# A change to a kernel

A Trainium2 kernel in raw Bass. Each change is traced through the code before it is run; then its result is given, and at the end why.

## The inputs

The reference program's inputs, by name, type and shape:

~~~text
L0_attn_x: float32 [4, 256, 256]
L0_attn_Wq: float32 [256, 2048]
L0_attn_bq: float32 [2048]
L0_attn_Wk: float32 [256, 2048]
L0_attn_bk: float32 [2048]
L0_attn_Wv: float32 [256, 2048]
L0_attn_bv: float32 [2048]
L0_attn_Wo: float32 [2048, 256]
L0_attn_bo: float32 [256]
L0_ffn_gate_w: float32 [8, 256]
L0_ffn_shared_wg: float32 [352, 256]
L0_ffn_shared_wu: float32 [352, 256]
L0_ffn_shared_wd: float32 [256, 352]
L0_ffn_exp_wg: float32 [8, 176, 256]
L0_ffn_exp_wu: float32 [8, 176, 256]
L0_ffn_exp_wd: float32 [8, 256, 176]
L1_attn_qkv_w: float32 [3072, 256]
L1_attn_qkv_b: float32 [3072]
L1_attn_out_w: float32 [256, 2048]
L1_attn_out_b: float32 [256]
L1_attn_sinks: float32 [32]
L1_ffn_gate_w: float32 [16, 256]
L1_ffn_gate_b: float32 [16]
L1_ffn_w1: float32 [16, 176, 256]
L1_ffn_b1: float32 [16, 176]
L1_ffn_w2: float32 [16, 256, 176]
L1_ffn_b2: float32 [16, 256]
L1_ffn_w3: float32 [16, 176, 256]
L1_ffn_b3: float32 [16, 176]
L1_ffn_ws1: float32 [352, 256]
L1_ffn_bs1: float32 [352]
L1_ffn_ws2: float32 [256, 352]
L1_ffn_bs2: float32 [256]
L1_ffn_ws3: float32 [352, 256]
L1_ffn_bs3: float32 [352]
~~~

## The kernel

This version passes the check below. Parts that the changes do not touch are left out, as marked.

~~~python
import math
from contextlib import ExitStack
import concourse.bass as bass
import numpy as np
from concourse import mybir
F32 = mybir.dt.float32
F32R = mybir.dt.float32r
BF16 = mybir.dt.bfloat16
ALU = mybir.AluOpType
ACT = mybir.ActivationFunctionType
AX = mybir.AxisListType
P = 128
B, T, D = 4, 256, 256
TOK = B * T
NT = TOK // P
KD = D // P
HALF = TOK // 2
# ... lines 18 to 21 left out
E = (8, 16)
TOPK = (2, 6)
NJ = tuple(-(-(e + 2) * FF // P) for e in E)
# ... lines 25 to 30 left out
WQ, WKV, WOC, WFF, WQKV = 512, 1024, 1024, 896, 768
# ... lines 32 to 34 left out
UNITS = 8
N_Q0, N_KV0, N_OUT, N_QKV1 = 8, 8, 4, 8
AT_Q0 = 0
AT_KV0 = AT_Q0 + N_Q0
AT_OUT = (AT_KV0 + N_KV0, AT_KV0 + N_KV0 + N_OUT + NJ[0] + N_QKV1)
# ... lines 40 to 43 left out
def program(nc, x, wq0, wkv0, bq0, bk0, bv0, wo, bo, wff, b1, b3, b2, gates, gate_b,
            wqkv1, bqkv1, sinks, rope_cos, rope_sin, out):
    with ExitStack() as ctx:
# ... lines 47 to 49 left out
        def sem(name):
            if name not in sems:
                sems[name] = ctx.enter_context(nc.semaphore(name))
            return sems[name]
# ... lines 54 to 56 left out
        raw = sb("raw", [P, 2, 1024])
        w_hi = sb("w_hi", [P, 2, 1024], F32R)
        w_lo = sb("w_lo", [P, 2, 1024], F32R)
        qo = sb("qo", [P, 16 * TOK])
        cw_t = sb("cw_t", [P, TOK], F32R)
        ident = sb("ident", [P, P])
        ident_r = sb("ident_r", [P, P], F32R)
        ident_b = sb("ident_b", [P, P], BF16)
        mask_b = sb("mask_b", [P, 2 * P], BF16)
        zeros_b = sb("zeros_b", [P, HALF], BF16)
# ... lines 67 to 72 left out
        b2_f = sb("b2_f", [P, D])
        b2_hi = sb("b2_hi", [P, D], F32R)
        b2_st = sb("b2_st", [P, D], F32R)
        gate_f = sb("gate_f", [P, 2, KD * P])
        gate_hi = sb("gate_hi", [P, 2, KD * P], F32R)
        gate_lo = sb("gate_lo", [P, 2, KD * P], F32R)
# ... lines 79 to 83 left out
        stats = sb("stats", [P, NT, 6])
        mv = sb("mv", [P, NT, 2])
        std = sb("std", [P, NT])
        rstd = sb("rstd", [P, NT])
        lg = sb("lg", [P, NT, E[1]])
        val = sb("val", [P, NT, E[1] + 8])
        rep = sb("rep", [P, NT, E[1] + 8])
        top8 = sb("top8", [P, NT, 8])
        red = sb("red", [P, 4, NT])
        prob = sb("prob", [P, NT, E[1]])
        cw = sb("cw", [P, NT, E[1]])
        cw_s = sb("cw_s", [P, NT, P], F32R)
# ... lines 96 to 101 left out
        vp = sb("vp", [P, NT, 3 * DH1])
        def group(**tiles):
            with ExitStack() as some:
                return [some.enter_context(nc.sbuf_tensor(n, shape, dt)) for n, (shape, dt) in tiles.items()]
        kt0, v0, qs, prb1, pt1 = group(
            kt0=([P, 2, TOK], F32), v0=([P, NT, 2 * DH0], F32), qs=([P, 2, T], F32),
            prb1=([P, 2, 1, 3 * P], F32), pt1=([P, 2, 1, 3 * P], F32))
        kt1, qt1, prb2, pt2, qkb, ra, rb, qkr = group(
            kt1=([P, 2, TOK], F32), qt1=([P, 2, TOK], F32), prb2=([P, 2, 2, 3 * P], F32), pt2=([P, 2, 2, 3 * P], F32),
# ... lines 111 to 117 stand in the diff
        prb, pt = {1: prb1, 2: prb2}, {1: pt1, 2: pt2}
        ps = ctx.enter_context(nc.psum_tensor("ps", [P, 8, 512], F32))
        s_x, s_out = sem("x_in"), sem("out_written")
        s_first, s_small = sem("first_small_in"), sem("small_in")
        w_in = [sem("w_in0"), sem("w_in1")]
        w_half, w_split, w_used = sem("w_half"), sem("w_split"), sem("w_used")
# ... lines 124 to 128 left out
        def load_chunk(sp, src, n_static, n, slot, width):
            if n_static is None or n_static >= 2:
                sp.wait_ge(w_split, n - 1)
            sp.dma_start(raw[:, slot, 0:width], src).then_inc(w_in[slot], 16)
        def split_chunk(pool, n_static, n, pair, slot, width, hi_only=0):
            pool.wait_ge(w_in[slot], pair * 16 + 16)
            if n_static is None or n_static >= 2:
                wait_apart(pool, w_used, n - 1)
            nc.gpsimd.tensor_copy(w_hi[:, slot, 0:width], raw[:, slot, 0:width]).then_inc(w_half, 1)
            pool.wait_ge(w_half, n + 1)
            nc.gpsimd.tensor_tensor(w_lo[:, slot, 0:width - hi_only], raw[:, slot, 0:width - hi_only],
                                    w_hi[:, slot, 0:width - hi_only].bitcast(F32), ALU.subtract).then_inc(w_split, 1)
# ... lines 141 to 144 left out
        def proj(dst, slot, col, width, stride, half):
            for k in range(KD):
                c = col + k * stride
                last = mm3(dst, w_hi[:, slot, c:c + width], w_lo[:, slot, c:c + width],
                           xt_hi[:, k, half * HALF:(half + 1) * HALF],
                           xt_lo[:, k, half * HALF:(half + 1) * HALF], k == 0, k == KD - 1)
# ... lines 151 to 165 left out
        def _(sp):
# ... lines 167 to 204 left out
        def _(pool):
# ... lines 206 to 211 left out
            split_chunk(pool, 0, 0, 0, 0, WQ)
# ... lines 213 to 216 left out
            nc.gpsimd.tensor_tensor(gate_lo[:], gate_f[:], gate_hi[:].bitcast(F32), ALU.subtract).then_inc(sem("gates"), 1)
            split_chunk(pool, 1, 1, 0, 1, WQ)
            nc.gpsimd.memset(mask_f[:], 0.0).then_inc(masks, 1)
            pool.wait_ge(masks, 1)
            nc.gpsimd.affine_select(out=mask_f[:, 0:P], in_=mask_f[:, 0:P], compare_op=ALU.is_gt, fill=MASKED,
                                    base=0, pattern=[[1, P]], channel_multiplier=-1).then_inc(masks, 1)
            nc.gpsimd.affine_select(out=mask_f[:, P:2 * P], in_=mask_f[:, P:2 * P], compare_op=ALU.is_ge, fill=MASKED,
                                    base=0, pattern=[[-1, P]], channel_multiplier=1).then_inc(masks, 1)
            pool.wait_ge(masks, 3)
            nc.gpsimd.tensor_copy(mask_b[:], mask_f[:]).then_inc(sem("consts"), 1)
            nc.gpsimd.tensor_copy(ident_r[:], ident[:]).then_inc(sem("consts"), 1)
            nc.gpsimd.tensor_copy(ident_b[:], ident[:]).then_inc(sem("consts"), 1)
            nc.gpsimd.memset(zeros_b[:], 0.0).then_inc(sem("consts"), 1)
            nc.gpsimd.memset(vp[:], 0.0).then_inc(sem("consts"), 1)
            with pool.Fori(1, N_Q0 // 2) as i:
                for slot in (0, 1):
                    split_chunk(pool, None, i * 2 + slot, i, slot, WQ)
            def split_high(n, pair, slot, width):
                pool.wait_ge(w_in[slot], pair * 16 + 16)
                wait_apart(pool, w_used, n - 1)
                nc.gpsimd.tensor_copy(w_hi[:, slot, 0:width], raw[:, slot, 0:width]).then_inc(w_half, 1)
            def split_low(n, slot, width):
# ... lines 239 to 247 stand in the diff
                for v in range(UNITS):
                    b, hh = v // 2, v % 2
                    if not (first and v < 2):
# ... lines 251 to 254 left out
                    if v == 2:
                        split_high(g + (AT_KV0 + 1), half + AT_KV0 // 2 + (1 if par else 0), 1 - par, WKV)
                    if v == 3:
                        split_low(g + (AT_KV0 + 1), 1 - par, WKV)
            pool_i = [None]
            def groups_pool(body):
                body(0, 0, first=True)
                with pool.Fori(0, N_KV0 // 2 - 1) as i:
# ... lines 263 to 266 left out
                body(N_KV0 - 1, 1, last=True)
            groups_pool(heads0)
            def split_out(l):
                split_chunk(pool, None, AT_OUT[l] + 1, AT_OUT[l] // 2, 1, WOC)
                with pool.Fori(1, N_OUT // 2) as i:
                    for slot in (0, 1):
                        split_chunk(pool, None, i * 2 + (AT_OUT[l] + slot), i + AT_OUT[l] // 2, slot, WOC)
            def split_experts(l):
                def one(j, pair, slot, early=False):
                    n = j + AT_FF[l]
                    pool.wait_ge(w_in[slot], pair * 16 + (AT_FF[l] // 2 * 16 + 16))
                    if early:
                        wait_apart(pool, w_used, n - 1)
                    else:
                        wait_apart(pool, sem(f"wr{l}"), j * 2 - 2)
                    nc.gpsimd.tensor_copy(w_hi[:, slot, 0:DOWN], raw[:, slot, 0:DOWN]).then_inc(w_half, 1)
                    pool.wait_ge(w_half, n + 1)
                    nc.gpsimd.tensor_tensor(w_lo[:, slot, 0:SEL], raw[:, slot, 0:SEL],
                                            w_hi[:, slot, 0:SEL].bitcast(F32), ALU.subtract).then_inc(sem(f"up_split{l}"), 1)
                    if not early:
                        wait_apart(pool, w_used, n - 1)
                    nc.gpsimd.tensor_copy(w_hi[:, slot, DOWN:WFF], raw[:, slot, DOWN:WFF]).then_inc(sem(f"down_half{l}"), 1)
                    pool.wait_ge(sem(f"down_half{l}"), j + 1)
                    nc.gpsimd.tensor_tensor(w_lo[:, slot, DOWN:WFF], raw[:, slot, DOWN:WFF],
                                            w_hi[:, slot, DOWN:WFF].bitcast(F32), ALU.subtract).then_inc(w_split, 1)
# ... lines 292 to 329 left out
            nc.gpsimd.tensor_copy(w_hi[:, 0, WQKV:WOC], raw[:, 0, WQKV:WOC]).then_inc(w_rest, 1)
            pool.wait_ge(w_rest, 1)
            nc.gpsimd.tensor_tensor(w_lo[:, 0, WQKV:WOC], raw[:, 0, WQKV:WOC],
                                    w_hi[:, 0, WQKV:WOC].bitcast(F32), ALU.subtract).then_inc(w_rest, 1)
# ... lines 334 to 336 left out
        def _(pe):
            def transpose_norm(l):
                for t in range(NT):
                    pe.wait_ge(sem(f"xn{l}"), t + 1)
                    for k in range(KD):
# ... lines 342 to 345 left out
            def logits(l, half):
                for k in range(KD):
                    g = slice(k * P, (k + 1) * P)
                    r = slice(half * HALF, (half + 1) * HALF)
                    last = mm3(ps[:, LOGITS[l] + half, :], gate_hi[:, l, g], gate_lo[:, l, g],
                               xt_hi[:, k, r], xt_lo[:, k, r], k == 0, k == KD - 1)
# ... lines 352 to 363 left out
                        last = nc.tensor.transpose(ps[:, bank + hh, c * P:(c + 1) * P],
                                                   prb[parts][:, u % 2, hh, c * P:(c + 1) * P], ident[:])
                last.then_inc(sem(f"p_t{parts}"), 1)
# ... lines 367 to 373 stand in the diff
                            pe.wait_ge(w_rest, 2)
                        for r in range(4):
                            pe.wait_ge(sem(f"o_split{l}"), i * 8 + (slot * 4 + r + 1))
                            for m in range(KD):
                                c = r * D + m * P
# ... lines 379 to 405 stand in the diff
                    proj(ps[:, 4 if half == 0 else 7, :], slot, 0, P, P, half).then_inc(sem(f"g{l}"), 1)
                    if not first:
# ... lines 408 to 411 left out
                    nc.tensor.matmul(ps[:, 6, :], w_hi[:, slot, SEL:DOWN], cw_t[:, half * HALF:(half + 1) * HALF],
                                     start=True, stop=True).then_inc(sem(f"wr{l}"), 1)
                def down(j, slot, half, st, stop=False):
                    if half == 0:
                        pe.wait_ge(w_split, j + (AT_FF[l] + 1))
                    pe.wait_ge(sem(f"h_lo{l}"), st + 1)
                    for m in range(KD):
                        c = DOWN + m * P
                        last = mm3(ps[:, m + 2 * half, :], w_hi[:, slot, c:c + P], w_lo[:, slot, c:c + P],
                                   h_hi[:, half, :], h_lo[:, half, :], False, stop)
# ... lines 422 to 428 stand in the diff
                        jj = k // 2
                        up(i * 2 + jj, jj % 2, k % 2, st)
                        down(i * 2 + (k - 1) // 2, ((k - 1) // 2) % 2, (k - 1) % 2, st - 1)
                with pe.Fori(0, loops) as i:
# ... lines 433 to 437 left out
            def gate_and_back(l):
                for half in (0, 1):
                    pe.wait_ge(sem(f"prod{l}"), 2 * half + 2)
                    for t in range(4):
                        for m in range(KD):
                            c = (half * 4 + t) * P
                            last = nc.tensor.transpose(ps[:, 4 + half * 2 + t // 2, (t % 2) * D + m * P:(t % 2) * D + (m + 1) * P],
                                                       s_t[:, m, c:c + P], ident[:])
# ... lines 446 to 449 left out
            def queries(i, first):
                for slot in (0, 1):
                    pe.wait_ge(w_split, i * 2 + (slot + 1))
                    for cc in (0, 1):
                        for half in (0, 1):
# ... lines 455 to 459 left out
                            last.then_inc(w_used if (cc, half) == (1, 1) else sem(f"q0_ps{half}"), 1)
# ... lines 461 to 469 left out
            def keys0(g, par, hh, half, n, first=False):
                if not first:
                    pe.wait_ge(sem("k0"), g * 4 + n)
                proj(ps[:, 6, :], par, hh * KD * P, P, P, half).then_inc(sem("k0_ps"), 1)
            def values0(g, par, n, first=False):
# ... lines 475 to 477 left out
                proj_tok(ps[:, 7, T:2 * T], par, 4 * P, T, 2 * n + 1).then_inc(sem("v0_ps") if n < 3 else w_used, 1)
# ... lines 479 to 491 left out
            def heads_out0(g, v, first):
                b, hh = v % 8 // 2, v % 2
                pe.wait_ge(sem("pt1"), g * 8 + (v + 1))
                if not (first and v < 2):
                    pe.wait_ge(sem("o_evac1"), g * 8 + (v - 1))
# ... lines 497 to 502 left out
                                 start=False, stop=True).then_inc(sem("o_ps1"), 1)
            def transposed0(g, v, first):
# ... lines 505 to 514 stand in the diff
                    scores0(g, v, first)
                    if not (first and v < 2):
                        transposed0(g, v - 2, first)
# ... lines 518 to 523 left out
                    if v >= 5 and not last:
                        if v == 5:
                            pe.wait_ge(w_split, g + (AT_KV0 + 2))
# ... lines 527 to 531 left out
            g = N_KV0 - 1
            transposed0(g, 6, False)
            heads_out0(g, 5, False)
# ... lines 535 to 541 stand in the diff
            transpose_norm(1)
            def projected1(g, par, t, first=False):
                if not first:
                    pe.wait_ge(sem("qkv1"), g * 8 + t)
                proj_tok(ps[:, 7, 0:QKV1], par, 0, QKV1, t).then_inc(sem("qkv1_ps") if t < NT - 1 else w_used, 1)
            def transposed_qk(g, b):
                pe.wait_ge(sem("roped"), g * 8 + (2 * b + 2))
                for t in (2 * b, 2 * b + 1):
                    for c in range(3):
                        at = (c % 2) * T + (t % 2) * P
                        last = nc.tensor.transpose(ps[:, 4 + c // 2, at:at + P], qkr[:, t % 4, c * P:(c + 1) * P], ident[:])
                last.then_inc(sem("qk_t"), 1)
# ... lines 554 to 571 left out
                    pe.wait_ge(sem("pt2"), g * 8 + v)
# ... lines 573 to 575 left out
            def heads_out1(g, v, first):
                b = v % 8 // 2
                pe.wait_ge(sem("pt2"), g * 8 + (v + 1))
                if not (first and v < 1):
                    pe.wait_ge(sem("o_evac2"), g * 8 + v)
# ... lines 581 to 586 left out
            pe.wait_ge(w_split, AT_QKV1 + 1)
# ... lines 588 to 598 left out
            def heads1(g, par, first=False, last=False):
                for v in range(UNITS):
                    if v % 2 and not (last and v == 7):
                        if not (first and v < 3):
                            pe.wait_ge(sem("pt2"), g * 8 + (v - 2))
# ... lines 604 to 611 left out
                    elif not last:
                        if v == 4:
                            pe.wait_ge(w_split, g + (AT_QKV1 + 2))
                        projected1(g + 1, 1 - par, v - 4)
            groups(pe, heads1)
            g = N_QKV1 - 1
            transposed1(g, 6, False, 4)
            heads_out1(g, 5, False)
# ... lines 620 to 626 stand in the diff
        @block.scalar
        def _(act):
            def load_table(func):
                nc.scalar.activation(warm[:, 1:2], warm[:, 0:1], func)
            def norm(l):
                for half in (0, 1):
                    act.wait_ge(sem(f"mv{l}"), 4 * half + 4)
                    t = slice(4 * half, 4 * half + 4)
                    nc.scalar.activation(std[:, t], mv[:, t, 1], ACT.Sqrt, bias=eps_c[:], scale=1.0).then_inc(sem(f"std{l}"), 1)
                for half in (0, 1):
                    act.wait_ge(sem(f"xn_t{l}"), half + 1)
                    for k in range(KD):
                        nc.scalar.activation(xt_hi[:, k, half * HALF:(half + 1) * HALF], ps[:, k + 2 * half, :], ACT.Copy)\
                            .then_inc(sem(f"xt_hi{l}"), 1)
            def logits_out(l):
                for half in (0, 1):
                    act.wait_ge(sem(f"lg{l}"), half + 1)
                    nc.scalar.activation(lg_t[:, half * HALF:(half + 1) * HALF], ps[:, LOGITS[l] + half, :], ACT.Copy)\
                        .then_inc(sem(f"lg_t{l}"), 1)
            def token_logits(l, dst, func, done):
                act.wait_ge(sem(f"lg_tok{l}"), 2)
                for half in (0, 1):
                    nc.scalar.activation(dst[:, half * 4:half * 4 + 4, 0:E[l]],
                                         ps[:, LOGITS[l] + 2 + half, :].rearrange("p (t c) -> p t c", c=P)[:, :, 0:E[l]],
                                         func).then_inc(done, 1)
            def exps(g, u, parts, first):
# ... lines 653 to 655 left out
                for hh in range(parts):
                    bank = u % 2 if parts == 1 else (u % 2) * 2 + hh
                    for qt in (0, 1):
                        c = slice(0, P) if qt == 0 else slice(P, 3 * P)
# ... lines 660 to 665 left out
            def evac_transposed(g, u, parts, bank, first):
                act.wait_ge(sem(f"p_t{parts}"), g * 8 + (u + 1))
                if not (first and u < 2):
# ... lines 669 to 701 stand in the diff
                        act.wait_ge(sem(f"gu{l}"), st - 1)
                    wait_apart(act, sem(f"g{l}"), st + 1)
                    nc.scalar.activation(sg[:, half, :], ps[:, 4 if half == 0 else 7, :], ACT.Silu,
                                         bias=b1_c[l][:, bass.ds(j, 1)], scale=1.0).then_inc(sem(f"silu{l}"), 1)
                def high(j, half, st):
                    act.wait_ge(sem(f"gw{l}"), st + 1)
                    if not (isinstance(st, int) and st < 2):
                        if half:
                            act.wait_ge(w_used, j + AT_FF[l])
                        else:
                            act.wait_ge(sem(f"h_used{l}"), j)
                    nc.scalar.activation(h_hi[:, half, :], hw[:, half, :], ACT.Copy).then_inc(sem(f"h_hi{l}"), 1)
                def four(i, first):
                    for k in range(4):
# ... lines 716 to 718 left out
                        high(j, k % 2, st)
                four(0, True)
                steps = 2 * NJ[l]
                with act.Fori(1, steps // 4) as i:
                    four(i, False)
                for st in range(steps // 4 * 4, steps):
                    silu(st // 2, st % 2, st)
                    high(st // 2, st % 2, st)
                for half in (0, 1):
                    if half == 0:
                        act.wait_ge(sem(f"h_used{l}"), NJ[l])
                    else:
                        act.wait_ge(w_used, AT_FF[l] + NJ[l])
                    for m in range(KD):
# ... lines 733 to 736 left out
            def heads(l, i, r):
                if l == 0:
                    return qo[:].rearrange("p (b h t) -> p b h t", b=B, t=T)[:, :, bass.ds(i * 8 + r, 1), :]\
                        .rearrange("p b h t -> p b (h t)")
                return qo[:].rearrange("p (g n) -> p g n", n=TOK)[:, bass.ds(i * 8 + r, 1), :]\
                    .rearrange("p g (b t) -> p (g b) t", b=B)
            act.wait_ge(sem("eps"), 1)
            nc.scalar.activation(warm[:, 0:1], eps_c[:], ACT.Copy).then_inc(sem("warm"), 1)
# ... lines 745 to 748 left out
            def queries(i):
                for c in range(4):
                    act.wait_ge(sem("q0_ps0"), i * 4 + (c + 1))
                    nc.scalar.activation(q_view[:, 0:HALF, bass.ds(i * 4 + c, 1)].rearrange("p t c -> p (t c)"), ps[:, (c % 2) * 2, :],
# ... lines 753 to 762 left out
            with act.Fori(1, N_Q0 // 2) as i:
                queries(i)
            def keys0(g, hh, half, n):
                wait_apart(act, sem("k0_ps"), g * 4 + (n + 1))
                nc.scalar.activation(kt0[:, hh, half * HALF:(half + 1) * HALF], ps[:, 6, :], ACT.Identity,
# ... lines 768 to 770 left out
            def heads0(g, par, first=False, last=False):
                for v in range(UNITS):
                    if not (first and v < 2):
                        evac_transposed(g, v - 2, 1, 2 + v % 2, first)
                    exps(g, v, 1, first)
                    if v in (1, 3):
# ... lines 777 to 786 stand in the diff
            token_logits(1, lg, ACT.Copy, sem("lg"))
            load_table(ACT.Exp)
            def queries1(g, b):
                act.wait_ge(sem("qk_t"), g * 4 + (b + 1))
                nc.scalar.activation(qt1[:, :, b * T:(b + 1) * T], ps[:, 4, :].rearrange("p (c t) -> p c t", c=2), ACT.Copy)\
                    .then_inc(sem("qt1"), 1)
            queries1(0, 0)
            def heads1(g, par, first=False, last=False):
                for v in range(UNITS):
                    if v % 2 and not (last and v == 7):
                        queries1(g + 1 if v == 7 else g, (v + 1) // 2 % 4)
                    if not (first and v < 2):
                        evac_transposed(g, v - 2, 2, 4, first)
                    exps(g, v, 2, first)
# ... lines 801 to 810 stand in the diff
            def heads(l, i, r):
                if l == 0:
                    return qo[:].rearrange("p (b h t) -> p b h t", b=B, t=T)[:, :, bass.ds(i * 8 + r, 1), :]\
                        .rearrange("p b h t -> p b (h t)")
                return qo[:].rearrange("p (g n) -> p g n", n=TOK)[:, bass.ds(i * 8 + r, 1), :]\
                    .rearrange("p g (b t) -> p (g b) t", b=B)
# ... lines 817 to 824 left out
            def norm_apply(l, half):
                h = slice(half * 4, half * 4 + 4)
# ... lines 827 to 829 left out
                for t in range(half * 4, half * 4 + 4):
                    nc.vector.tensor_scalar(xn[:, t, :], xres[:, t, :], mv[:, t, 0:1], rstd[:, t:t + 1],
                                            ALU.subtract, ALU.mult).then_inc(sem(f"xn{l}"), 1)
            def norm_low(l, half):
                for k in range(KD):
                    h = slice(half * HALF, (half + 1) * HALF)
                    dve.wait_ge(sem(f"xt_hi{l}"), 2 * half + k + 1)
                    nc.vector.tensor_tensor(xt_lo[:, k, h], ps[:, k + 2 * half, :], xt_hi[:, k, h].bitcast(F32),
                                            ALU.subtract).then_inc(sem(f"xt{l}"), 1)
            routed = {0: 0, 1: 0}
            def step(l, ins):
                routed[l] += 1
                ins.then_inc(sem(f"route{l}"), 1)
            def settle(l):
                dve.wait_ge(sem(f"route{l}"), routed[l])
            def shift_logits():
                dve.wait_ge(sem("lg"), 2)
                step(1, nc.vector.tensor_reduce(red[:, 0, :], lg[:], AX.X, ALU.max))
                settle(1)
                nc.vector.tensor_tensor(lg[:], lg[:], red[:, 0, :].unsqueeze(2).to_broadcast([P, NT, E[1]]),
                                        ALU.subtract).then_inc(sem("shifted"), 1)
            def scores_of(l):
                e = E[l]
                sc = prob[:, :, 0:e]
                step(l, nc.vector.memset(val[:, :, e:e + 8], PAD))
                if l == 1:
                    dve.wait_ge(sem("prob1"), 1)
                    step(l, nc.vector.tensor_reduce(red[:, 1, :], sc, AX.X, ALU.add))
                    settle(l)
                    step(l, nc.vector.reciprocal(red[:, 2, :], red[:, 1, :]))
                    settle(l)
                    step(l, nc.vector.tensor_tensor(sc, sc, red[:, 2, :].unsqueeze(2).to_broadcast([P, NT, e]), ALU.mult))
                    settle(l)
                    step(l, nc.vector.tensor_tensor(val[:, :, 0:e], sc, gate_b_c[:].unsqueeze(1).to_broadcast([P, NT, e]), ALU.add))
                else:
                    dve.wait_ge(sem("prob0"), 2)
                    step(l, nc.vector.tensor_copy(val[:, :, 0:e], sc))
            def choose(l):
                e = E[l]
                settle(l)
                for t in range(NT):
                    step(l, nc.vector.max(top8[:, t, :], val[:, t, 0:e + 8]))
                settle(l)
                step(l, nc.vector.memset(top8[:, :, TOPK[l]:8], PAD))
                settle(l)
                for t in range(NT):
                    step(l, nc.vector.match_replace(rep[:, t, 0:e + 8], top8[:, t, :], val[:, t, 0:e + 8], CHOSEN))
# ... lines 877 to 884 stand in the diff
                settle(l)
                if l == 0:
                    step(l, nc.vector.tensor_reduce(red[:, 0, :], cw[:, :, 0:e], AX.X, ALU.add))
                    settle(l)
                    step(l, nc.vector.tensor_scalar(red[:, 1, :], red[:, 0, :], 1e-20, None, ALU.add))
                    settle(l)
                    step(l, nc.vector.reciprocal(red[:, 2, :], red[:, 1, :]))
                    settle(l)
                    step(l, nc.vector.tensor_tensor(cw[:, :, 0:e], cw[:, :, 0:e],
                                                    red[:, 2, :].unsqueeze(2).to_broadcast([P, NT, e]), ALU.mult))
                    settle(l)
                    step(l, nc.vector.tensor_scalar(cw[:, :, 0:e], cw[:, :, 0:e], ROUTE_SCALE0, None, ALU.mult))
                    settle(l)
                for q in (0, 2):
                    step(l, nc.vector.tensor_copy(cw_s[:, :, 32 * q:32 * q + e], cw[:, :, 0:e]))
                    step(l, nc.vector.memset(cw_s[:, :, 32 * q + e:32 * q + e + 1].bitcast(F32), 1.0))
                settle(l)
                for q in (1, 3):
                    step(l, nc.vector.tensor_tensor(cw_s[:, :, 32 * q:32 * q + e], cw[:, :, 0:e],
                                                    cw_s[:, :, 0:e].bitcast(F32), ALU.subtract))
                settle(l)
                nc.vector.memset(red[:, 3, 0:1], 0.0).then_inc(sem(f"cw{l}"), 1)
# ... lines 907 to 920 left out
            def normalised(g, u, parts):
# ... lines 922 to 930 left out
                for hh in range(parts):
                    for qt in (0, 1):
                        c = slice(0, P) if qt == 0 else slice(P, 3 * P)
# ... lines 934 to 946 stand in the diff
                    dve.wait_ge(sem(f"silu{l}"), st + 1)
                    dve.wait_ge(sem(f"u{l}"), st + 1)
                    nc.vector.scalar_tensor_tensor(hf[:, half, :], ps[:, 5, :], b3_c[l][:, bass.ds(j, 1)], sg[:, half, :],
                                                   ALU.add, ALU.mult).then_inc(sem(f"gu{l}"), 1)
                    dve.wait_ge(sem(f"gu{l}"), st + 1)
                    dve.wait_ge(sem(f"wr{l}"), st + 1)
                    if not first:
                        dve.wait_ge(sem(f"h_hi{l}"), st - 1)
                    nc.vector.tensor_tensor(hw[:, half, :], ps[:, 6, :], hf[:, half, :], ALU.mult).then_inc(sem(f"gw{l}"), 1)
                    dve.wait_ge(sem(f"h_hi{l}"), st + 1)
                    nc.vector.tensor_tensor(h_lo[:, half, :], hw[:, half, :], h_hi[:, half, :].bitcast(F32), ALU.subtract)\
                        .then_inc(sem(f"h_lo{l}"), 1)
                def four(i, first):
                    for k in range(4):
                        step((0 if first else i * 2) + k // 2, k % 2, k if first else i * 4 + k)
                four(0, True)
                steps = 2 * NJ[l]
                with dve.Fori(1, steps // 4) as i:
                    four(i, False)
                for st in range(steps // 4 * 4, steps):
                    step(st // 2, st % 2, st)
                for half in (0, 1):
                    for m in range(KD):
                        dve.wait_ge(sem(f"gate{l}"), 2 * half + m + 1)
                        h = slice(half * HALF, (half + 1) * HALF)
                        nc.vector.tensor_tensor(s_t[:, m, h], s_t[:, m, h],
# ... lines 973 to 987 left out
            def queries(i):
                for c in range(4):
                    if c % 2:
                        dve.wait_ge(w_used, i * 2 + (AT_Q0 + c // 2 + 1))
                    else:
                        dve.wait_ge(sem("q0_ps1"), i * 2 + (c // 2 + 1))
                    nc.vector.tensor_scalar(q_view[:, HALF:TOK, bass.ds(i * 4 + c, 1)].rearrange("p t c -> p (t c)"),
# ... lines 995 to 997 left out
                    if isinstance(i, int) and c:
                        (scores_of, choose, weigh)[c - 1](0)
            dve.wait_ge(s_first, 16 * NFIRST)
            queries(0)
# ... lines 1002 to 1011 stand in the diff
                else:
                    dve.wait_ge(w_used, g + (AT_KV0 + 1))
                nc.vector.tensor_copy(v0[:, 2 * n:2 * n + 2, :].rearrange("p a b -> p (a b)"), ps[:, 7, :]).then_inc(sem("v0"), 1)
            def results0(g, v):
# ... lines 1016 to 1018 left out
                nc.vector.tensor_scalar(qo[:, bass.ds(g_of * 2 * T + (b * H0 * T + hh * T), T)], ps[:, 4 + v % 2, 0:T],
                                        bv_c[:, bass.ds(g_of * 2 + hh, 1)], None, ALU.add).then_inc(sem("o_evac1"), 1)
            values0(0, 0)
            def heads0(g, par, first=False, last=False):
                for v in range(UNITS):
# ... lines 1024 to 1026 left out
                    if not (first and v < 3):
                        results0(g, v - 3)
                    if v in (0, 2, 4):
# ... lines 1030 to 1040 stand in the diff
            for half in (0, 1):
                norm_low(1, half)
            nc.vector.memset(kt1[64:P, 0, :], 0.0)
            nc.vector.memset(kt1[0:64, 1, :], 0.0)
            def tile1(g, t):
                N = g * 8 + t
                if t < NT - 1:
                    dve.wait_ge(sem("qkv1_ps"), g * 7 + (t + 1))
                else:
                    dve.wait_ge(w_used, g + (AT_QKV1 + 1))
# ... lines 1051 to 1058 left out
            def keys1(g, b):
                dve.wait_ge(sem("qk_t"), g * 4 + (b + 1))
                for a in (0, 1):
                    rows = slice(64 * a, 64 * a + 64)
                    nc.vector.tensor_copy(kt1[rows, a, b * T:(b + 1) * T], ps[rows, 5, 0:T]).then_inc(sem("kt1"), 1)
            def results1(g, v):
# ... lines 1065 to 1067 left out
                nc.vector.tensor_copy(qo[:, bass.ds(g_of * 2 * TOK + (pr * TOK + b * T), T)], ps[:, 6, 0:T])\
                    .then_inc(sem("o_evac2"), 1)
# ... lines 1070 to 1072 left out
            def heads1(g, par, first=False, last=False):
                for v in range(UNITS):
# ... lines 1075 to 1081 left out
                    if v < 4:
                        tile1(g, v + 4)
                    elif not last:
# ... lines 1085 to 1097 stand in the diff
    d_half = DH1 // 2
    freq = theta ** (np.arange(0, DH1, 2, dtype=np.float32) / DH1)
    concentration = 0.1 * math.log(scaling) + 1.0
    low = d_half * math.log(icl / (beta * 2 * math.pi)) / math.log(theta)
    high = d_half * math.log(icl / (alpha * 2 * math.pi)) / math.log(theta)
    ramp = np.clip((np.arange(d_half, dtype=np.float32) - low) / (high - low), 0.0, 1.0)
# ... lines 1104 to 1125 left out
def pack_experts(l, gate, up, down):
    g, u, d = (rows(a, l) for a in (gate, up, down))
    def stationary(a):
        return a.reshape(NJ[l], P, KD, P).transpose(0, 3, 2, 1).reshape(NJ[l], P, KD * P)
    return np.concatenate([stationary(g), stationary(u), selection(l), d.reshape(NJ[l], P, D)], 2)
# ... lines 1131 to 1190 left out
~~~

## The check

Each version is built for the chip and then run in the instruction-level simulator with its race detector on. The run must end, and the outputs must be finite and agree with the reference within bounds. A version can fail by a data race, a semaphore race, a deadlock, NaN or inf, wrong values, a read of memory that it has not written, or a refusal by the build. The simulator fills memory that was never written with NaN and refuses most reads of bytes that still belong to an earlier tile.

## Change 1, to the kernel above

~~~diff
--- before.py
+++ after.py
@@ -111,7 +111,9 @@
             qkb=([P, 2, QK1], F32), ra=([P, 2, QK1], F32), rb=([P, 2, QK1], F32), qkr=([P, 4, QKV1], F32))
         with nc.sbuf_tensor("xn", [P, NT, D], F32) as xn, nc.sbuf_tensor("lg_t", [P, TOK], F32) as lg_t, \
                 nc.sbuf_tensor("s_t", [P, KD, TOK], F32) as s_t:
-            o_hi, o_lo, mask_f = group(o_hi=([P, 2, TOK], F32R), o_lo=([P, 2, TOK], F32R), mask_f=([P, 2 * P], F32))
+            mask_f, _, o_sp = group(mask_f=([P, 2 * P], F32), behind=([P, 6 * P], F32), o_sp=([P, 2, 2, TOK], F32R))
+            o_hi = [o_sp[:, 1 - slot, 0, :] for slot in (0, 1)]
+            o_lo = [o_sp[:, 1 - slot, 1, :] for slot in (0, 1)]
             sg, hf, hw, h_hi, h_lo = group(
                 sg=([P, 2, HALF], F32), hf=([P, 2, HALF], F32), hw=([P, 2, HALF], F32),
                 h_hi=([P, 2, HALF], F32R), h_lo=([P, 2, HALF], F32R))
@@ -239,9 +241,16 @@
                 pool.wait_ge(w_half, n + 1)
                 nc.gpsimd.tensor_tensor(w_lo[:, slot, 0:width], raw[:, slot, 0:width],
                                         w_hi[:, slot, 0:width].bitcast(F32), ALU.subtract).then_inc(w_split, 1)
-            nc.gpsimd.tensor_copy(b2_hi[:], b2_f[:]).then_inc(sem("consts"), 1)
             pool.wait_ge(s_small, 16 * NSMALL)
-            split_chunk(pool, None, AT_KV0, AT_KV0 // 2, 0, WKV)
+            pool.wait_ge(w_in[0], AT_KV0 // 2 * 16 + 16)
+            pool.wait_ge(w_used, AT_KV0 - 1)
+            for part, half, done, n in ((slice(0, 2 * D), sem("first_half"), sem("first_keys"), 1),
+                                        (slice(2 * D, WKV), w_half, w_split, AT_KV0 + 1)):
+                nc.gpsimd.tensor_copy(w_hi[:, 0, part], raw[:, 0, part]).then_inc(half, 1)
+                pool.wait_ge(half, n)
+                nc.gpsimd.tensor_tensor(w_lo[:, 0, part], raw[:, 0, part], w_hi[:, 0, part].bitcast(F32),
+                                        ALU.subtract).then_inc(done, 1)
+            nc.gpsimd.tensor_copy(b2_hi[:], b2_f[:]).then_inc(sem("b2_hi"), 1)
             pool.wait_ge(sem("q0_evac_act"), N_Q0 * 2)
             pool.wait_ge(sem("q0_evac_dve"), N_Q0 * 2)
             def heads0(g, par, first=False, last=False):
@@ -367,7 +376,14 @@
             def out_projection(l):
                 for bank in range(4):
                     nc.tensor.matmul(ps[:, bank, :], zeros_b[:, 0:P], zeros_b[:], start=True, stop=False)
-                with pe.Fori(0, N_OUT // 2) as i:
+                for i in range(N_OUT // 2):
+                    if i == 1:
+                        pe.wait_ge(sem(f"o_evac{l + 1}"), N_KV0 * UNITS)
+                        pe.wait_ge(sem(f"cw{l}"), 1)
+                        for t in range(NT):
+                            last = nc.tensor.transpose(ps[:, 4 + t // 4, (t % 4) * P:(t % 4 + 1) * P].bitcast(F32R),
+                                                       cw_s[:, t, :], ident_r[:])
+                        last.then_inc(sem(f"cw_tp{l}"), 1)
                     for slot in (0, 1):
                         pe.wait_ge(w_split, i * 2 + (AT_OUT[l] + slot + 1))
                         if l == 1 and slot == 0:
@@ -379,27 +395,12 @@
                                 for half in (0, 1):
                                     h = slice(half * HALF, (half + 1) * HALF)
                                     last = mm3(ps[:, m + 2 * half, :], w_hi[:, slot, c:c + P], w_lo[:, slot, c:c + P],
-                                               o_hi[:, r % 2, h], o_lo[:, r % 2, h], False, False)
+                                               o_hi[r % 2][:, h], o_lo[r % 2][:, h], False, False)
                             last.then_inc(sem(f"o_used{l}") if r < 3 else w_used, 1)
                 for bank in range(4):
                     last = nc.tensor.matmul(ps[:, bank, :], zeros_b[:, 0:P], zeros_b[:], start=False, stop=True)
                 last.then_inc(sem(f"s_acc{l}"), 1)
             def experts(l):
-                pe.wait_ge(sem(f"cw{l}"), 1)
-                for t in range(NT):
-                    last = nc.tensor.transpose(ps[:, 4 + t // 4, (t % 4) * P:(t % 4 + 1) * P].bitcast(F32R),
-                                               cw_s[:, t, :], ident_r[:])
-                last.then_inc(sem(f"cw_tp{l}"), 1)
-                pe.wait_ge(sem(f"cw_t{l}"), 2)
-                pe.wait_ge(sem("b2"), 2)
-                pe.wait_ge(sem(f"s_t{l}"), 4)
-                for half in (0, 1):
-                    for m in range(KD):
-                        if l == 1:
-                            nc.tensor.matmul(ps[:, m + 2 * half, :], b2_st[:, m * P:(m + 1) * P],
-                                             cw_t[:, half * HALF:(half + 1) * HALF], start=True, stop=False)
-                        else:
-                            nc.tensor.matmul(ps[:, m + 2 * half, :], zeros_b[:, 0:P], zeros_b[:], start=True, stop=False)
                 def up(j, slot, half, st, first=False):
                     if half == 0:
                         pe.wait_ge(sem(f"up_split{l}"), j + 1)
@@ -422,7 +423,17 @@
                     last.then_inc(w_used if half else sem(f"h_used{l}"), 1)
                 steps = 2 * NJ[l]
                 loops = (steps - 1) // 4
+                pe.wait_ge(sem(f"cw_t{l}"), 2)
                 up(0, 0, 0, 0, first=True)
+                pe.wait_ge(sem("b2"), 2)
+                pe.wait_ge(sem(f"s_t{l}"), 4)
+                for half in (0, 1):
+                    for m in range(KD):
+                        if l == 1:
+                            nc.tensor.matmul(ps[:, m + 2 * half, :], b2_st[:, m * P:(m + 1) * P],
+                                             cw_t[:, half * HALF:(half + 1) * HALF], start=True, stop=False)
+                        else:
+                            nc.tensor.matmul(ps[:, m + 2 * half, :], zeros_b[:, 0:P], zeros_b[:], start=True, stop=False)
                 def four(i):
                     for k in (1, 2, 3, 4):
                         st = i * 4 + k
@@ -505,10 +516,11 @@
                 if not (first and v < 2):
                     pe.wait_ge(sem("pt1"), g * 8 + (v - 1))
                 transposes_of(v, g * 8 + v, 1, 2 + v % 2)
-            pe.wait_ge(sem("consts"), 6)
-            pe.wait_ge(w_split, AT_KV0 + 1)
+            pe.wait_ge(sem("consts"), 5)
+            pe.wait_ge(sem("first_keys"), 1)
             keys0(0, 0, 0, 0, 0, first=True)
             keys0(0, 0, 1, 0, 1)
+            pe.wait_ge(w_split, AT_KV0 + 1)
             values0(0, 0, 0, first=True)
             def heads0(g, par, first=False, last=False):
                 for v in range(UNITS):
@@ -535,7 +547,6 @@
             transposed0(g, 7, False)
             heads_out0(g, 6, False)
             heads_out0(g, 7, False)
-            pe.wait_ge(sem("o_evac1"), N_KV0 * UNITS)
             out_projection(0)
             experts(0)
             gate_and_back(0)
@@ -620,7 +631,6 @@
             transposed1(g, 7, False, 4)
             heads_out1(g, 6, False)
             heads_out1(g, 7, False)
-            pe.wait_ge(sem("o_evac2"), N_QKV1 * UNITS)
             out_projection(1)
             experts(1)
             gate_and_back(1)
@@ -669,33 +679,35 @@
                     act.wait_ge(sem(f"o_ps{parts}"), g * 8 + (u - 1))
                 nc.scalar.activation(pt[parts][:, u % 2, 0:parts, :], ps[:, bank:bank + parts, 0:3 * P], ACT.Copy)\
                     .then_inc(sem(f"pt{parts}"), 1)
-            def out_projection(l):
-                def high(i, r, first=False):
-                    if first and r < 2:
+            def high(l, i, r):
+                if i == 0 and r < 2:
+                    act.wait_ge(sem(f"o_evac{l + 1}"), UNITS)
+                else:
+                    if i == 0 and r == 2:
                         act.wait_ge(sem(f"o_evac{l + 1}"), N_KV0 * UNITS)
+                    c, at = divmod(r - 2, 4)
+                    if at < 3:
+                        act.wait_ge(sem(f"o_used{l}"), i * 6 + (3 * c + at + 1))
                     else:
-                        c, at = divmod(r - 2, 4)
-                        if at < 3:
-                            act.wait_ge(sem(f"o_used{l}"), i * 6 + (3 * c + at + 1))
-                        else:
-                            act.wait_ge(w_used, i * 2 + (AT_OUT[l] + c + 1))
-                    nc.scalar.activation(o_hi[:, r % 2, :].rearrange("p (b t) -> p b t", b=B), heads(l, i, r), ACT.Copy)\
-                        .then_inc(sem(f"o_hi{l}"), 1)
-                for r in range(8):
-                    high(0, r, first=True)
-                with act.Fori(1, N_OUT // 2) as i:
+                        act.wait_ge(w_used, i * 2 + (AT_OUT[l] + c + 1))
+                nc.scalar.activation(o_hi[r % 2].rearrange("p (b t) -> p b t", b=B), heads(l, i, r), ACT.Copy)\
+                    .then_inc(sem(f"o_hi{l}"), 1)
+            def out_projection(l, ahead):
+                for i in range(N_OUT // 2):
                     for r in range(8):
-                        high(i, r)
+                        if i or r >= ahead:
+                            high(l, i, r)
+                        if (i, r) == (1, 1):
+                            act.wait_ge(sem(f"cw_tp{l}"), 1)
+                            for half in (0, 1):
+                                nc.scalar.activation(cw_t[:, half * HALF:(half + 1) * HALF], ps[:, 4 + half, :], ACT.Copy)\
+                                    .then_inc(sem(f"cw_t{l}"), 1)
                 act.wait_ge(sem(f"s_acc{l}"), 1)
                 for half in (0, 1):
                     for m in range(KD):
                         nc.scalar.activation(s_t[:, m, half * HALF:(half + 1) * HALF], ps[:, m + 2 * half, :], ACT.Identity,
                                              bias=bo_c[:, l, m:m + 1], scale=1.0).then_inc(sem(f"s_t{l}"), 1)
             def experts(l):
-                act.wait_ge(sem(f"cw_tp{l}"), 1)
-                for half in (0, 1):
-                    nc.scalar.activation(cw_t[:, half * HALF:(half + 1) * HALF], ps[:, 4 + half, :], ACT.Copy)\
-                        .then_inc(sem(f"cw_t{l}"), 1)
                 load_table(ACT.Silu)
                 def silu(j, half, st):
                     if not (isinstance(st, int) and st < 2):
@@ -777,10 +789,12 @@
                         keys0(g, v // 2, 1, 2 + v // 2)
                     if v in (5, 6) and not last:
                         keys0(g, v - 5, 0, 4 + v - 5)
+                    if v >= 6 and last:
+                        high(0, 0, v - 6)
             groups(act, heads0)
             for v in (6, 7):
                 evac_transposed(N_KV0 - 1, v, 1, 2 + v % 2, False)
-            out_projection(0)
+            out_projection(0, 2)
             experts(0)
             norm(1)
             logits_out(1)
@@ -801,10 +815,13 @@
                     if last and v == 4:
                         act.wait_ge(sem("shifted"), 1)
                         nc.scalar.activation(prob[:], lg[:], ACT.Exp).then_inc(sem("prob1"), 1)
+                    if last and v == 7:
+                        act.wait_ge(sem("qk_t"), N_QKV1 * 4)
+                        high(1, 0, 0)
             groups(act, heads1)
             for v in (6, 7):
                 evac_transposed(N_QKV1 - 1, v, 2, 4, False)
-            out_projection(1)
+            out_projection(1, 1)
             experts(1)
         @block.vector
         def _(dve):
@@ -877,8 +894,9 @@
             def weigh(l):
                 e = E[l]
                 sc = prob[:, :, 0:e]
-                step(l, nc.vector.memset(cw_s[:].bitcast(F32), 0.0))
-                settle(l)
+                if l == 0:
+                    step(l, nc.vector.memset(cw_s[:].bitcast(F32), 0.0))
+                    settle(l)
                 step(l, nc.vector.tensor_scalar(cw[:, :, 0:e], rep[:, :, 0:e], CHOSEN, None, ALU.is_equal))
                 settle(l)
                 step(l, nc.vector.tensor_tensor(cw[:, :, 0:e], cw[:, :, 0:e], sc, ALU.mult))
@@ -934,13 +952,18 @@
                         last = nc.vector.tensor_scalar(prb[parts][:, u % 2, hh, c], prb[parts][:, u % 2, hh, c],
                                                        rinv[:, u % 2, qt, hh:hh + 1], None, ALU.mult)
                 last.then_inc(sem(f"normed{parts}"), 1)
-            def out_projection(l):
-                with dve.Fori(0, N_OUT // 2) as i:
+            def low(l, i, r):
+                dve.wait_ge(sem(f"o_hi{l}"), i * 8 + (r + 1))
+                nc.vector.tensor_tensor(o_lo[r % 2].rearrange("p (b t) -> p b t", b=B), heads(l, i, r),
+                                        o_hi[r % 2].bitcast(F32).rearrange("p (b t) -> p b t", b=B), ALU.subtract)\
+                    .then_inc(sem(f"o_split{l}"), 1)
+            def out_projection(l, ahead):
+                for i in range(N_OUT // 2):
                     for r in range(8):
-                        dve.wait_ge(sem(f"o_hi{l}"), i * 8 + (r + 1))
-                        nc.vector.tensor_tensor(o_lo[:, r % 2, :].rearrange("p (b t) -> p b t", b=B), heads(l, i, r),
-                                                o_hi[:, r % 2, :].bitcast(F32).rearrange("p (b t) -> p b t", b=B), ALU.subtract)\
-                            .then_inc(sem(f"o_split{l}"), 1)
+                        if i or r >= ahead:
+                            low(l, i, r)
+                        if (l, i, r) == (1, 1, 0):
+                            weigh(1)
             def experts(l):
                 def step(j, half, st):
                     first = isinstance(st, int) and st < 2
@@ -1002,10 +1025,6 @@
             with dve.Fori(1, N_Q0 // 2) as i:
                 queries(i)
             dve.wait_ge(s_small, 16 * NSMALL)
-            dve.wait_ge(sem("consts"), 6)
-            nc.vector.tensor_copy(b2_st[0:64, :], b2_f[0:64, :]).then_inc(sem("b2"), 1)
-            nc.vector.tensor_tensor(b2_st[64:P, :], b2_f[64:P, :], b2_hi[64:P, :].bitcast(F32), ALU.subtract)\
-                .then_inc(sem("b2"), 1)
             def values0(g, n):
                 if n < 3:
                     dve.wait_ge(sem("v0_ps"), g * 3 + (n + 1))
@@ -1030,11 +1049,17 @@
                         values0(g, v // 2 + 1)
                     if v == 7 and not last:
                         values0(g + 1, 0)
+                    if v >= 6 and last:
+                        low(0, 0, v - 6)
             groups(dve, heads0)
             normalised(N_KV0 - 1, 7, 1)
             for v in (5, 6, 7):
                 results0(N_KV0 - 1, v)
-            out_projection(0)
+            dve.wait_ge(sem("b2_hi"), 1)
+            nc.vector.tensor_copy(b2_st[0:64, :], b2_f[0:64, :]).then_inc(sem("b2"), 1)
+            nc.vector.tensor_tensor(b2_st[64:P, :], b2_f[64:P, :], b2_hi[64:P, :].bitcast(F32), ALU.subtract)\
+                .then_inc(sem("b2"), 1)
+            out_projection(0, 2)
             experts(0)
             for half in (0, 1):
                 norm_apply(1, half)
@@ -1085,13 +1110,17 @@
                         tile1(g + 1, v - 4)
                     elif v == 4:
                         shift_logits()
+                    elif v == 5:
+                        scores_of(1)
+                    elif v == 6:
+                        choose(1)
                     else:
-                        (scores_of, choose, weigh)[v - 5](1)
+                        low(1, 0, 0)
             groups(dve, heads1)
             normalised(N_QKV1 - 1, 7, 2)
             for v in (5, 6, 7):
                 results1(N_QKV1 - 1, v)
-            out_projection(1)
+            out_projection(1, 1)
             experts(1)
 def rope_tables():
     theta, scaling, alpha, beta, icl = 150000.0, 32.0, 1.0, 32.0, 128
~~~

### Trace

1. The hunks in order.
 - SBUF groups: mask_f moves to the front, `behind` pads, and `o_sp` replaces o_hi/o_lo with the slots swapped.
 - Pool: the first WKV chunk is split in two parts (`first_half`, `first_keys`), and b2_hi is copied later on its own semaphore.
 - PE out_projection: a Python loop; the cw transposes into banks 4-5 move in at i == 1, along with the o_evac wait.
 - PE experts: `up(0,...)` now precedes the bank 0-3 seeds.
 - PE layer 0 start: consts 5 and first_keys; two waits on o_evac before out_projection are removed.
 - ACT: `high(l, i, r)` may run inside the last heads loop (r = 0, 1 for layer 0; r = 0 for layer 1), and cw_t moves.
 - DVE: `low` likewise; cw_s is zeroed in layer 0 only; b2_st moves; weigh(1) moves after low(1,1,0).

2. Addresses. `group` closes its ExitStack before returning, so successive groups lie over the same bytes; xn, lg_t and s_t start at the same base and push the next group up by 8192 + 4096 + 8192 = 20480. mask_f is at 20480-21504, behind at 21504-24576, o_sp at 24576-40960. With the swap, o_hi[1] = 24576-28672, o_lo[1] = 28672-32768, o_hi[0] = 32768-36864, o_lo[0] = 36864-40960.

3. Layer 0 tiles: kt0 0-8192; v0 8 × 256 × 4 = 8192, to 16384 (the v0 copy moves two token tiles from 512 columns, so 2·DH0 = 256); qs to 18432; prb1 to 21504; pt1 to 24576. Does the early high(0,0,0..1) touch live attention data? pt1 ends exactly where o_sp starts, so no. mask_f now shares bytes with prb1, but it is last read for mask_b, and PE passes `pe.wait_ge(sem("consts"), 5)` before any layer 0 score.

4. Is consts right at 5? mask_b, ident_r, ident_b, zeros_b and vp make five, with b2_hi now on its own semaphore. The first two keys0 calls read weight columns 0-511, exactly the `slice(0, 2 * D)` part. w_half had 8 increments from chunks 0-7; the second part brings it to 9 = AT_KV0 + 1. w_split likewise reaches 9, which values0 awaits.

5. Source of early heads: layer 0 heads 0 and 1 come from group 0, complete at o_evac1 = 8 = UNITS. In layer 1, rows 0 and 1 of qo are g_of 0 with pr 0 and 1, complete at o_evac2 = 8. The data is ready in both layers.

6. Layer 1 tiles at the same base: kt1 to 8192, qt1 to 16384, prb2 2·2·384·4 = 6144 to 22528, pt2 to 28672, then qkb, ra, rb, qkr. pt2 slot 0 is 22528-25600 and slot 1 is 25600-28672. Early high(1,0,0) writes 32768-36864, over rope scratch and qkr; `act.wait_ge(sem("qk_t"), N_QKV1 * 4)` waits for 32, the last transposes reading qkr, so that access is ordered.

7. What about r = 1 in layer 1? It writes o_hi[1], 24576-28672: the last 1024 bytes of pt2 slot 0 and all of slot 1. It is issued by `out_projection(1, 1)`, directly after `evac_transposed(N_QKV1 - 1, v, 2, 4, False)` for v = 6, 7. Its wait is `if i == 0 and r < 2: act.wait_ge(sem(f"o_evac{l + 1}"), UNITS)`, that is o_evac2 ≥ 8, long since met. The full count of 64 is asked only at `r == 2`. The old code asked for 64 at r = 0 and 1.

8. Can another ACT wait cover it? The final evacuation waits p_t2 ≥ 64 and o_ps2 ≥ 7·8 + 6 = 62, which reaches heads_out1(7, 5) only. heads_out1(7, 6) needs o_ps2 = 63 and (7, 7) needs 64; no ACT wait names these before high(1,0,1). On PE the order is `heads_out1(g, 6, False)`, `heads_out1(g, 7, False)`, the latter behind `pe.wait_ge(sem("pt2"), g * 8 + (v + 1))` = 64. That 64th increment comes from the ACT copy immediately preceding high(1,0,1). So ACT's overwrite and PE's read of pt2 slot 1 both become free at the same point. The body of heads_out1 is partly left out, but the pt2 wait before it and the o_ps wait guarding pt reuse show it reads that tile. Nothing orders the two.

9. Remaining places. PE's zeroing of banks 0-3 now lacks o_evac, but the last heads_out waits pt = 64, behind ACT's score and transpose reads. Banks 4-5 are overwritten at i == 1 only after o_evac 64. For i = 1, r = 0: divmod(-2, 4) = (-1, 2) gives o_used 6, the six non-final uses of the first trip; r = 1 gives w_used AT_OUT + 2.

10. Deadlock? weigh(1) follows low(1,1,0), which needs o_hi 9, which needs o_used 6, all from PE's first trip; PE's second trip then waits cw1, and ACT's cw_t follows high(1,1). No cycle. `up(0,...)` waits cw_t 2, so banks 4 and 5 have been read. Unzeroed cw_s in layer 1 keeps layer 0 zeros outside the columns rewritten (16 values plus the one).

11. The forecast is an unordered write by ACT into the tail of pt2 against PE's last layer 1 head products, present on every schedule since no wait separates them. The layer 0 run-ahead has no such overlap. A data race should be reported before any value comparison; altered values would only be a consequence.

Verdict before the run: it fails with a data race (chance of passing: 8 in 100).

### Result

The version failed with a data race.

~~~text
RaceCondition: Single-core race (core 0)
WRITE(o_sp) without proper synchronization with prior op READ(pt2) which is PE instruction #3899, but this WRITE is only synchronized with PE instructions through #3896.
Prior Instruction I-4056 :  PE Matmult out=[dt.float32@ps_set+3072:[[4096, 128], [1, 256]]] in=[dt.float32@pt2_set+384:[[1536, 128], [1, 256]], dt.float32@vp_set+1152:[[1536, 128], [1, 128]]] start_tensor_calc=False stop_tensor_calc=False tile_size=(128, 128) tile_position=(0, 0) 
Current Instruction I-5547 : ACT Activation wait:S[o_evac2]>=8 out=[dt.float32r@o_sp_set:[[4096, 128], [1, 1024]]] in=[dt.float32@qo_set+1024:[[16384, 128], [1, 1024]], 0, 1, 0] func=ActivationFunctionType.Copy  update:S[o_hi1]++1
~~~

## Trying a fix

Steps 7 and 8 found it: ACT I-5547 is `high(1, 0, 1)`, released by `o_evac2` >= 8; the PE read at `pt2` element 384 lies in slot 0, whose tail it overwrites. That write must follow all heads; waiting for 64 there leaves every run-ahead copy early.

~~~diff
--- before.py
+++ after.py
@@ -682,5 +682,5 @@
             def high(l, i, r):
                 if i == 0 and r < 2:
-                    act.wait_ge(sem(f"o_evac{l + 1}"), UNITS)
+                    act.wait_ge(sem(f"o_evac{l + 1}"), N_KV0 * UNITS if (l, r) == (1, 1) else UNITS)
                 else:
                     if i == 0 and r == 2:
~~~

The 64th `o_evac2` comes from `results1` of the last unit, which likely follows its `o_ps2`, so both `pt2` slots are then read. DVE reaches that count before `out_projection(1, 1)` and needs only `high(1, 0, 0)` from ACT, so no cycle arises. `weigh(1)` lost a settle, but the `o_hi1` chain orders `rep`. The remaining risk is a hidden second race over rope scratch, whose lines are left out; passing is likely. Chance of passing: 87 in 100.

The patched version passed the check.

The run confirms that waiting for 64 removes the race in the simulator; the patched version was not run on a chip. The patch cures the fault, giving up the start of `high(1, 0, 1)` before DVE's last evacuation, slightly more than PE's reads require. That `results1` waits on `o_ps2` is a guess at left-out lines. "needs only `high(1, 0, 0)` from ACT" is false: DVE also needs ACT's last exps and `pt2` copies, all issued before `high(1, 0, 1)`.

## Why change 1 failed

The rule, as the message states it: a write must be ordered after earlier reads of the same bytes. Before the change r = 0 and 1 both waited for `N_KV0 * UNITS`, which covered every head product as well as the source.

A chip is exposed too: the Trainium skill's architecture overview says engines run in parallel and unsynchronised access to shared memory is a real hazard. Neither version was run on a chip, so whether values would be corrupted there was not tested.

The trace in hindsight. The forecast before the run was right; steps 7 and 8 decided it. The message names slot 0 (unit 6), which step 7 lists; step 8 stressed slot 1, which the message does not name. Step 8 rested on the left-out body of heads_out1; the message settles that it reads pt2. Its "both become free at the same point" is not exact: `heads_out1(7, 7)` also waits for `o_evac2` >= 63, so its read of slot 1 may be released later than ACT's write. Step 6's "over rope scratch and qkr" rested on the unprinted QK1. The patched version keeps the other moves of the change, including the layer 0 run-ahead and high(1,0,0), and the checker raised nothing against them.

To carry over. When a copy into bytes that an earlier group still occupies is moved ahead or given a weaker wait, check for each destination slot that the waits before it cover the last reads and writes of the old bytes, besides the readiness of its source; here 8 proved the source ready while pt2 was still to be read.
